# A change to a kernel

A Trainium2 kernel in Tile. Each change is traced through the code before it is run; then its result is given, and at the end why.

## The inputs

From the reference program:

~~~python
kernel_name = 'mk_adaln_ffn_d1_seqx_r4_cbbf86'
_drawn_inputs = setup_inputs
def setup_inputs(seed: int=0):
    np.random.seed(seed)
    _w = jnp.asarray
    def _rec_inputs():
        import jax
        import jax.numpy as jnp
        _rk = jax.random.key(seed)
        x = -7.109e-05 + 0.9999 * jax.random.normal(jax.random.fold_in(_rk, 1), (64, 64, 1024), jnp.float32)
        _lenS = 64 - jax.random.randint(jax.random.fold_in(_rk, 7), (64,), 0, max(1, 64 // 4) + 1, jnp.int32)
        _lenS2 = 64 - jax.random.randint(jax.random.fold_in(_rk, 8), (64,), 0, max(1, 64 // 4) + 1, jnp.int32)
        itok_B_0_15 = jax.random.randint(jax.random.fold_in(_rk, 11), (64,), 0, 16, jnp.int32)
        return (x, itok_B_0_15)
    x, itok_B_0_15 = _rec_inputs()
    def _L0_cond_setup():
        import jax, jax.numpy as jnp
        import numpy as np
        B, C, T = (64, 64, 1024)
        S, D = (16, 64)
        key = jax.random.key(seed)
        k1, k2, k3 = jax.random.split(key, 3)
        x = jax.random.normal(k1, (B, C, T), dtype=jnp.float32)
        condition = jax.random.randint(k2, (B,), 0, S, dtype=jnp.int64)
        bound = float(np.sqrt(6.0 / C))
        weights = jax.random.uniform(k3, (S, C, D), dtype=jnp.float32, minval=-bound, maxval=bound)
        return {'x': x, 'condition': condition, 'weights': weights}
    _L0_cond_all = _L0_cond_setup()
    _L0_cond_in = {k: v for k, v in _L0_cond_all.items() if k in ('weights',)}
    del _L0_cond_all
    def _L0_ffn_setup():
        import jax, jax.numpy as jnp
        import numpy as np
        NUM_EXPERTS = 4
        HIDDEN = 1024
        RANK = 8
        ALPHA = 8.0
        SCALE = ALPHA / RANK
        key = jax.random.key(seed)
        ks = jax.random.split(key, 6)
        B, T, H, E, R = (4, 1024, HIDDEN, NUM_EXPERTS, RANK)
        x = jax.random.normal(ks[0], (B, T, H), dtype=jnp.float32)
        W_up = jax.random.normal(ks[1], (H, H), dtype=jnp.float32) / np.sqrt(H)
        gate_w = jax.random.normal(ks[2], (E, H), dtype=jnp.float32) / np.sqrt(H)
        expert_bias = jnp.zeros((E,), dtype=jnp.float32)
        lora_A = jax.random.normal(ks[3], (E, R, H), dtype=jnp.float32) / np.sqrt(H)
        lora_B = jax.random.normal(ks[4], (E, H, R), dtype=jnp.float32) * 0.01
        return {'x': x, 'W_up': W_up, 'gate_w': gate_w, 'expert_bias': expert_bias, 'lora_A': lora_A, 'lora_B': lora_B}
    _L0_ffn_all = _L0_ffn_setup()
    _L0_ffn_in = {k: v for k, v in _L0_ffn_all.items() if k in ('W_up', 'gate_w', 'expert_bias', 'lora_A', 'lora_B')}
    del _L0_ffn_all
    return {'x': x, 'itok_B_0_15': itok_B_0_15, 'L0_cond_weights': _L0_cond_in['weights'], 'L0_ffn_W_up': _L0_ffn_in['W_up'], 'L0_ffn_gate_w': _L0_ffn_in['gate_w'], 'L0_ffn_expert_bias': _L0_ffn_in['expert_bias'], 'L0_ffn_lora_A': _L0_ffn_in['lora_A'], 'L0_ffn_lora_B': _L0_ffn_in['lora_B']}
def setup_inputs(seed=0):
    import zlib
    import numpy as np
    out = dict(_drawn_inputs(seed))
    spreads = {'L0_ffn_expert_bias': (0.0, 0.1)}
    factors = {}
    for name, (base, spread) in spreads.items():
        noise = np.random.default_rng([zlib.crc32(name.encode()), seed]).standard_normal(out[name].shape)
        drawn = base * np.exp(spread * noise) if base else spread * noise
        out[name] = jnp.asarray(drawn.astype(out[name].dtype))
    for name, factor in factors.items():
        out[name] = (out[name] * factor).astype(out[name].dtype)
    return out
~~~

## The kernel

This version passes the check below.

~~~python
from contextlib import ExitStack
import concourse.bass as bass
import concourse.tile as tile
from concourse import mybir
from concourse.masks import make_identity
from concourse._compat import with_exitstack
F32 = mybir.dt.float32
F32R = mybir.dt.float32r
BF16 = mybir.dt.bfloat16
I32 = mybir.dt.int32
ALU = mybir.AluOpType
AX = mybir.AxisListType
P = 128
KC = 8
KH = KC // 2
H = KC * P
E, R = 4, 8
ER = E * R
G = E + ER
NW = G + H
NB = NW // 2
CUT = 264
LEFT = 512 - CUT
COLS = ((0, 354), (354, 354), (708, 352))
WARM = 32
GATE = (("lg", E), ("mx", 1), ("sc", E), ("m2", 1), ("zm", ER))
HALVES = (slice(0, 64), slice(64, 128))
class InOrder:
    def __init__(self, tc, engine):
        self.tc, self.engine = tc, engine
    def __getattr__(self, name):
        fn = getattr(self.engine, name)
        return lambda *a, **k: self.tc.keep_in_program_order(fn(*a, **k))
@with_exitstack
def kernel_body(
    ctx: ExitStack,
    tc: tile.TileContext,
    x: bass.AP,
    xt: bass.AP,
    cond: bass.AP,
    cw: bass.AP,
    w: bass.AP,
    bias: bass.AP,
    lb: bass.AP,
    out: bass.AP,
):
    nc = tc.nc
    NP = x.shape[0]
    NG = NP // 2
    tensor, vector, scalar, pool = (
        InOrder(tc, e) for e in (nc.tensor, nc.vector, nc.scalar, nc.gpsimd)
    )
    cpool = ctx.enter_context(tc.tile_pool(name="const", bufs=1))
    xp = ctx.enter_context(tc.tile_pool(name="xhalf", bufs=6))
    ap = ctx.enter_context(tc.tile_pool(name="a", bufs=4))
    tp = ctx.enter_context(tc.tile_pool(name="t", bufs=10))
    up = ctx.enter_context(tc.tile_pool(name="u", bufs=2))
    yp = ctx.enter_context(tc.tile_pool(name="y", bufs=3))
    wsp = ctx.enter_context(tc.tile_pool(name="wsel", bufs=4))
    sp = ctx.enter_context(tc.tile_pool(name="small", bufs=2))
    psum = ctx.enter_context(tc.tile_pool(name="ps", bufs=1, space=bass.MemoryType.PSUM))
    BLOCKS = ("B11", "B21", "T1", "B22", "T2", "T3", "T4")
    wh = {b: cpool.tile([P, KH, NB], F32R, name=f"h{b}") for b in BLOCKS}
    wl = {b: cpool.tile([P, KH, NB], F32R, name=f"l{b}") for b in BLOCKS}
    raw, As, us, ys, wsel, zs, os_, ts = ({} for _ in range(8))
    def temp(name):
        return tp.tile([P, NB], F32, name=name, tag="t")
    def load_half(i, hf):
        t = raw[i, hf] = xp.tile([P, KH, P], F32, name="xh", tag="xh")
        nc.sync.dma_start(t, xt[i][:, KH * hf : KH * hf + KH])
    def sums(g, name):
        a, b = 2 * g, 2 * g + 1
        t = tp.tile([P, KH, P], F32, name=name, tag="t")
        f, one, two = {
            "S1": (pool.tensor_add, (b, 0), (b, 1)),
            "S2": (pool.tensor_sub, (g, "S1"), (a, 0)),
            "S3": (pool.tensor_sub, (a, 0), (b, 0)),
            "S4": (pool.tensor_sub, (a, 1), (g, "S2")),
        }[name]
        f(t, raw[one], raw[two])
        raw[g, name] = t
    def source(g, name):
        return {
            "A11": (2 * g, 0),
            "A12": (2 * g, 1),
            "A21": (2 * g + 1, 0),
            "A22": (2 * g + 1, 1),
        }.get(name, (g, name))
    def split_a(g, name, k=slice(0, KH)):
        if k.start == 0:
            As[g, name] = [ap.tile([P, KH, P], F32R, name=m, tag=m) for m in ("ah", "al")]
        h, lo = As[g, name]
        src = raw[source(g, name)]
        scalar.copy(h[:, k], src[:, k])
        vector.tensor_sub(lo[:, k], src[:, k], h[:, k].bitcast(F32))
    def load_b(q, k):
        t = raw[q, k] = temp("wraw")
        i, j = int(q[1]) - 1, int(q[2]) - 1
        nc.sync.dma_start(t, w[j][:, KH * i + k])
    def split_b(q, k):
        scalar.copy(wh[q][:, k], raw[q, k])
        vector.tensor_sub(wl[q][:, k], raw[q, k], wh[q][:, k].bitcast(F32))
    def sum_b(q, k, engine=pool):
        t = raw[q, k] = temp(q)
        f, one, two = {
            "T1": (engine.tensor_sub, "B12", "B11"),
            "T3": (engine.tensor_sub, "B22", "B12"),
            "T2": (engine.tensor_add, "T3", "B11"),
            "T4": (engine.tensor_sub, "B21", "T2"),
        }[q]
        f(t, raw[one, k], raw[two, k])
    def chain():
        return psum.tile([P, 1024], F32, name="c", tag="c", bufs=3)
    def product(c, g, a, b, first, hooks):
        h, lo = As[g, a]
        for k in range(KH):
            for o, n in ((c[:, LEFT:512], slice(0, CUT)), (c[:, 512 : LEFT + NB], slice(CUT, NB))):
                for m, (l, r) in enumerate(((h, wh[b]), (h, wl[b]), (lo, wh[b]))):
                    tensor.matmul(
                        o,
                        l[:, k],
                        r[:, k, n],
                        start=first and k == 0 and m == 0,
                        stop=k == KH - 1 and m == 2,
                        skip_group_check=True,
                    )
            for kk, fn, *args in hooks:
                if kk == k:
                    fn(*args)
    def body(c):
        return c[:, LEFT : LEFT + NB]
    def u_tiles(i):
        if i not in us:
            us[i] = [up.tile([P, NW], F32R, name=m, tag=m) for m in ("uh", "ul")]
        return us[i]
    def u_split(i, hf, src, engine):
        n = slice(NB * hf, NB * hf + NB)
        h, lo = u_tiles(i)
        scalar.copy(h[:, n], src)
        engine.tensor_sub(lo[:, n], src, h[:, n].bitcast(F32))
    def u_of(i, hf, c):
        u_split(i, hf, body(c), vector)
    def u_sum(i, hf, c, t):
        s = temp("usum")
        vector.tensor_add(s, body(c), t)
        u_split(i, hf, s, pool)
    def keep(key, c):
        t = ts[key] = temp("t")
        scalar.copy(t, body(c))
    def keep_sum(key, c, t):
        s = ts[key] = temp("t")
        vector.tensor_add(s, body(c), ts[t])
    def load_y(i):
        ys[i] = yp.tile([P, H], F32, name="y", tag="y")
        nc.sync.dma_start(ys[i], x[i])
    def load_cond(i):
        t = wsel[i] = wsp.tile([P, 64], F32, name="wsel")
        pool.indirect_dma_start(
            out=t,
            out_offset=None,
            in_=cw,
            in_offset=bass.IndirectOffsetOnAxis(ap=idx[:, i : i + 1], axis=0),
        )
    def split_cond(i):
        b, t = bd[i % len(bd)], wsel.pop(i)
        for p in HALVES:
            scalar.copy(b[p, 0, p], t[p])
            vector.tensor_sub(b[p, 1, p], t[p], b[p, 0, p].bitcast(F32))
    def place():
        return psum.tile([P, 512], F32, name="o", tag="o", bufs=2)
    def apply(i, j):
        c0, n = COLS[j]
        c = slice(c0, c0 + n)
        b = bd[i % len(bd)]
        uh, ul = us[i]
        o = os_[i, j] = place()
        for m, (l, r) in enumerate(((b[:, 0], uh), (b[:, 1], uh), (b[:, 0], ul))):
            tensor.matmul(
                o[:, :n], l, r[:, c], start=m == 0, stop=m == 2, skip_group_check=True
            )
    def ycols(j):
        c0, n = COLS[j]
        s = G if j == 0 else 0
        return slice(s, n), slice(c0 + s - G, c0 + n - G)
    def gate(i):
        q = os_[i, 0]
        t = {m: sp.tile([P, n], F32, name=m) for m, n in GATE}
        zs[i] = sp.tile([P, 3, ER], F32, name="z3")
        vector.tensor_add(t["lg"], q[:, :E], bias_sb)
        vector.reduce_max(t["mx"], t["lg"], AX.X)
        vector.scalar_tensor_tensor(t["sc"], t["lg"], t["mx"], rank, ALU.is_equal, ALU.mult)
        vector.reduce_max(t["m2"], t["sc"], AX.X)
        vector.scalar_tensor_tensor(
            t["zm"].rearrange("p (e r) -> p e r", e=E),
            t["sc"].unsqueeze(2).to_broadcast([P, E, R]),
            t["m2"],
            q[:, E:G].rearrange("p (e r) -> p e r", e=E),
            ALU.is_equal,
            ALU.mult,
        )
        vector.tensor_copy(zs[i], t["zm"].unsqueeze(1).to_broadcast([P, 3, ER]))
    def turn(i):
        zp = place()
        tensor.transpose(zp[: 3 * ER, :P], zs[i].rearrange("p a b -> p (a b)"), ident)
        zt = zs[i] = sp.tile([3 * ER, P], F32R, name="zt")
        scalar.copy(zt, zp[: 3 * ER, :P])
        p = slice(2 * ER, 3 * ER)
        vector.tensor_sub(zt[p], zp[p, :P], zt[p].bitcast(F32))
    def delta(i, j):
        s, d = ycols(j)
        tensor.matmul(
            os_[i, j][:, s], zs[i], b3[:, d], start=False, stop=True, skip_group_check=True
        )
    def evict(i, j):
        s, d = ycols(j)
        vector.tensor_add(ys[i][:, d], os_.pop((i, j))[:, s], ys[i][:, d])
    def finish(i, j):
        apply(i, j)
        delta(i, j)
        evict(i, j)
    def store(i):
        nc.sync.dma_start(out[i], ys.pop(i))
    warm = cpool.tile([P, P], BF16, name="warm")
    vector.memset(warm, 0.0)
    wps = place()
    for a in range(WARM):
        tensor.matmul(wps[:, :P], warm, warm, start=True, stop=True)
    for i in range(2):
        raw[i, 0] = xp.tile([P, KH, P], F32, name="xh", tag="xh")
    for k in range(KH):
        load_b("B11", k)
        for i in range(2):
            nc.sync.dma_start(raw[i, 0][:, k], xt[i][:, k])
        split_b("B11", k)
        split_a(0, "A11", slice(k, k + 1))
        split_a(0, "A21", slice(k, k + 1))
    cond_sb = cpool.tile([P, NP], I32, name="cond_sb")
    for hf, p in enumerate(HALVES):
        nc.sync.dma_start(cond_sb[p], cond[hf : hf + 1].to_broadcast([64, NP]))
    row = cpool.tile([P, 1], I32, name="row")
    for p in HALVES:
        pool.iota(row[p], pattern=[[0, 1]], base=0, channel_multiplier=1)
    rowf = cpool.tile([P, 1], F32, name="rowf")
    pool.tensor_copy(rowf, row)
    ident = cpool.tile([P, P], F32, name="ident")
    make_identity(nc, ident)
    bd = [cpool.tile([P, 2, P], F32R, name=f"bd{n}") for n in range(4)]
    for b in bd:
        pool.memset(b.bitcast(F32), 0.0)
    rank = cpool.tile([P, E], F32, name="rank")
    for e in range(E):
        pool.memset(rank[:, e : e + 1], float(E - e))
    bias_sb = cpool.tile([P, E], F32, name="bias_sb")
    pool.dma_start(bias_sb, bias.to_broadcast([P, E]))
    idx = cpool.tile([P, NP], I32, name="idx")
    pool.tensor_scalar(idx, cond_sb, 64.0, rowf, ALU.mult, ALU.add)
    for i in range(2):
        load_cond(i)
    for i in range(2):
        load_half(i, 1)
    for k in range(KH):
        load_b("B21", k)
    def first_t1(k):
        sum_b("T1", k, vector)
        split_b("T1", k)
        load_b("B22", k)
    def load_b3():
        b3f = yp.tile([3 * ER, H], F32, name="b3f", tag="y")
        for a in range(3):
            nc.sync.dma_start(b3f[ER * a : ER * a + ER], lb)
        scalar.copy(b3, b3f)
        p = slice(ER, 2 * ER)
        pool.tensor_sub(b3[p], b3f[p], b3[p].bitcast(F32))
    b3 = cpool.tile([3 * ER, H], F32R, name="b3")
    def load_more(k):
        for q in ("B22", "B12", "B11", "B21"):
            load_b(q, k)
    def more_b(k):
        sum_b("T3", k)
        sum_b("T2", k)
        sum_b("T4", k)
        for q in ("T2", "T3", "T4"):
            split_b(q, k)
    c1, c2 = chain(), chain()
    product(c1, 0, "A11", "B11", True, [(0, split_b, "B21", 0), (2, split_a, 0, "A12"), (3, split_b, "B21", 1)])
    keep("t1", c1)
    for k in range(KH):
        load_b("B12", k)
    product(c2, 0, "A21", "B11", True, [(0, split_b, "B21", 2), (1, split_b, "B21", 3), (2, split_a, 0, "A22"), (3, first_t1, 0)])
    keep("tq", c2)
    product(c1, 0, "A12", "B21", False, [(0, first_t1, 1), (2, first_t1, 2), (3, split_cond, 0)])
    u_of(0, 0, c1)
    for i in (3, 2):
        for hf in range(2):
            load_half(i, hf)
    product(c2, 0, "A22", "B21", False, [(0, first_t1, 3), (1, split_b, "B22", 0), (2, split_b, "B22", 1), (3, apply, 0, 0)])
    u_of(1, 0, c2)
    load_y(0)
    c3 = chain()
    product(c3, 0, "A11", "T1", True, [(0, gate, 0), (1, split_b, "B22", 2), (2, split_b, "B22", 3), (3, split_cond, 1)])
    load_b3()
    load_y(1)
    load_more(0)
    load_cond(2)
    product(c3, 0, "A12", "B22", False, [(0, turn, 0), (1, apply, 1, 0), (1, sums, 1, "S1"), (1, sums, 1, "S2"), (2, more_b, 0)])
    u_sum(0, 1, c3, ts["t1"])
    load_more(1)
    load_cond(3)
    c1 = chain()
    product(c1, 0, "A21", "T1", True, [(0, delta, 0, 0), (0, evict, 0, 0), (0, gate, 1), (1, more_b, 1)])
    load_more(2)
    product(c1, 0, "A22", "B22", False, [(0, turn, 1), (1, finish, 0, 1), (1, finish, 0, 2), (1, store, 0), (2, more_b, 2), (3, split_a, 1, "A11"), (3, delta, 1, 0), (3, evict, 1, 0)])
    u_sum(1, 1, c1, ts["tq"])
    load_more(3)
    def steps(g):
        a, b = 2 * g, 2 * g + 1
        last = g == NG - 1
        first = g == 1
        nxt = not last
        h = [[] for _ in range(7)]
        pa, pb = a - 2, a - 1
        def at(s, k, fn, *args):
            h[s].append((k, fn, *args))
        c = {}
        cp = chains.get(g - 1)
        if first:
            at(0, 0, more_b, 3)
            at(0, 1, split_a, g, "S2")
            at(0, 2, split_a, g, "S1")
            at(0, 3, finish, pb, 1)
            at(1, 0, finish, pb, 2)
            at(1, 0, store, pb)
            at(1, 2, sums, g, "S3")
            at(1, 2, sums, g, "S4")
        else:
            at(0, 0, split_a, g, "S1")
            at(0, 0, lambda: u_sum(pb, 0, cp["c2"], ts["t1"]))
            at(0, 1, turn, pa)
            at(0, 3, delta, pa, 0)
            at(1, 0, evict, pa, 0)
            at(1, 1, finish, pa, 1)
            at(1, 3, finish, pa, 2)
            at(1, 3, store, pa)
            at(2, 0, split_cond, pb)
            at(2, 1, apply, pb, 0)
            at(2, 2, gate, pb)
            at(3, 1, turn, pb)
            at(3, 3, delta, pb, 0)
            at(3, 3, evict, pb, 0)
            at(4, 1, finish, pb, 1)
            at(4, 2, finish, pb, 2)
            at(4, 2, store, pb)
        at(1, 0, lambda: keep("t1", c["c1"]))
        if not last:
            order = [("c1", "A11", "B11"), ("c2", "S2", "T2"), ("c3", "S1", "T1"), ("c1", "A12", "B21"), ("c2", "S3", "T3"), ("c3", "S4", "B22"), ("c2", "A22", "T4")]
            at(1, 1, split_a, g, "A12")
            at(2, 0, lambda: keep_sum("t6", c["c2"], "t1"))
            at(2, 1, split_a, g, "S3")
            at(3, 0, lambda: keep_sum("t5", c["c3"], "t1"))
            at(3, 1, split_a, g, "S4")
            at(4, 0, lambda: u_of(a, 0, c["c1"]))
            at(4, 1, split_a, g, "A22")
            at(5, 0, lambda: u_sum(b, 1, c["c2"], ts["t5"]))
            at(5, 0, split_cond, a)
            at(5, 2, apply, a, 0)
            at(6, 0, lambda: u_sum(a, 1, c["c3"], ts["t6"]))
            at(6, 1, gate, a)
            at(0, 3, load_half, b + 2, 0)
            at(0, 3, load_half, b + 2, 1)
            at(1, 3, load_half, a + 2, 0)
            at(1, 3, load_half, a + 2, 1)
            at(2, 1, load_cond, a + 2)
            at(2, 1, load_cond, b + 2)
            at(3, 1, sums, g + 1, "S1")
            at(3, 2, sums, g + 1, "S2")
            at(5, 1, split_a, g + 1, "A11")
            at(5, 3, sums, g + 1, "S3")
            at(6, 2, split_a, g + 1, "S2")
            at(6, 3, sums, g + 1, "S4")
        else:
            order = [("c1", "A11", "B11"), ("c2", "S2", "T2"), ("c1", "A12", "B21"), ("c2", "S3", "T3"), ("c3", "S1", "T1"), ("c2", "A22", "T4"), ("c3", "S4", "B22")]
            at(0, 1, split_a, g, "A12")
            at(1, 1, split_a, g, "S3")
            at(2, 0, lambda: keep_sum("t6", c["c2"], "t1"))
            at(3, 0, lambda: u_of(a, 0, c["c1"]))
            at(2, 2, split_a, g, "A22")
            at(3, 2, split_a, g, "S4")
            at(4, 0, lambda: keep_sum("t7", c["c2"], "t1"))
            at(4, 0, split_cond, a)
            at(4, 0, split_cond, b)
            at(4, 3, apply, a, 0)
            at(5, 0, lambda: u_sum(b, 1, c["c3"], ts["t7"]))
            at(5, 0, gate, a)
            at(5, 2, turn, a)
            at(5, 3, delta, a, 0)
            at(5, 3, evict, a, 0)
            at(6, 0, lambda: u_sum(b, 0, c["c2"], ts["t1"]))
            at(6, 3, apply, b, 0)
        at(3, 2, load_y, a)
        at(5, 2, load_y, b)
        if not last:
            pass
        chains[g] = c
        seen = set()
        for s, (n, l, r) in enumerate(order):
            if n not in seen:
                c[n] = chain()
            product(c[n], g, l, r, n not in seen, h[s])
            seen.add(n)
        if last:
            u_sum(a, 1, c["c3"], ts["t6"])
            gate(b)
            finish(a, 1)
            turn(b)
            delta(b, 0)
            evict(b, 0)
            finish(b, 1)
            finish(a, 2)
            store(a)
            finish(b, 2)
            store(b)
    chains = {}
    for g in range(1, NG):
        steps(g)
_OUTS = [((64, 64, 1024), 'float32')]
def kernel(**inputs):
    import numpy as _np
    import concourse.bacc as _bacc
    import concourse.tile as _tile
    from concourse import mybir as _mybir
    from concourse.bass_utils import run_bass_kernel_spmd as _run
    a = {n: _np.asarray(v) for n, v in inputs.items()}
    NP = 32
    x = a["x"].reshape(NP, P, KC * P)
    xt = x.reshape(NP, P, KC, P).transpose(0, 3, 2, 1)
    w = _np.concatenate(
        [a["L0_ffn_gate_w"], a["L0_ffn_lora_A"].reshape(ER, KC * P), a["L0_ffn_W_up"]]
    )
    w = w.T.reshape(KC, P, NW).transpose(1, 0, 2)
    arrays = {
        "x": x,
        "xt": xt,
        "cond": a["itok_B_0_15"].reshape(NP, 2).T,
        "cw": a["L0_cond_weights"].reshape(16 * 64, 64),
        **{f"w{j}": w[:, :, NB * j : NB * j + NB] for j in range(2)},
        "bias": a["L0_ffn_expert_bias"].reshape(1, E),
        "lb": a["L0_ffn_lora_B"].transpose(0, 2, 1).reshape(ER, KC * P),
    }
    arrays = {f"in_{n}_dram": _np.ascontiguousarray(v) for n, v in arrays.items()}
    nc = _bacc.Bacc("TRN2", target_bir_lowering=False, num_devices=1)
    args = {
        n: nc.dram_tensor(n, v.shape, _mybir.dt.from_np(v.dtype), kind="ExternalInput").ap()
        for n, v in arrays.items()
    }
    g = lambda n: args[f"in_{n}_dram"]
    y = nc.dram_tensor("out_0_dram", (NP, P, KC * P), F32, kind="ExternalOutput").ap()
    with _tile.TileContext(nc) as tc:
        kernel_body(
            tc, g("x"), g("xt"), g("cond"), g("cw"), [g("w0"), g("w1")], g("bias"), g("lb"), y
        )
    r = _run(nc, [arrays], core_ids=[0])
    return r.results[0]["out_0_dram"].reshape(64, 64, 1024)
~~~

## The check

Each version is built for the chip and then run in the instruction-level simulator with its race detector on. The run must end, and the outputs must be finite and agree with the reference within bounds. A version can fail by a data race, a semaphore race, a deadlock, NaN or inf, wrong values, a read of memory that it has not written, or a refusal by the build. The simulator fills memory that was never written with NaN and refuses most reads of bytes that still belong to an earlier tile. Tile gives a tile its slot at its first write; tiles of one tag take their slots in the order in which the code first writes them, while other ready work may be reordered; a deadlock over slots is found when the kernel is built.

## Change 1, to the kernel above

~~~diff
--- before.py
+++ after.py
@@ -72,10 +72,10 @@
         a, b = 2 * g, 2 * g + 1
         t = tp.tile([P, KH, P], F32, name=name, tag="t")
         f, one, two = {
-            "S1": (pool.tensor_add, (b, 0), (b, 1)),
-            "S2": (pool.tensor_sub, (g, "S1"), (a, 0)),
-            "S3": (pool.tensor_sub, (a, 0), (b, 0)),
-            "S4": (pool.tensor_sub, (a, 1), (g, "S2")),
+            "S1": (vector.tensor_add, (b, 0), (b, 1)),
+            "S2": (vector.tensor_sub, (g, "S1"), (a, 0)),
+            "S3": (vector.tensor_sub, (a, 0), (b, 0)),
+            "S4": (vector.tensor_sub, (a, 1), (g, "S2")),
         }[name]
         f(t, raw[one], raw[two])
         raw[g, name] = t
@@ -100,13 +100,13 @@
     def split_b(q, k):
         scalar.copy(wh[q][:, k], raw[q, k])
         vector.tensor_sub(wl[q][:, k], raw[q, k], wh[q][:, k].bitcast(F32))
-    def sum_b(q, k, engine=pool):
+    def sum_b(q, k):
         t = raw[q, k] = temp(q)
         f, one, two = {
-            "T1": (engine.tensor_sub, "B12", "B11"),
-            "T3": (engine.tensor_sub, "B22", "B12"),
-            "T2": (engine.tensor_add, "T3", "B11"),
-            "T4": (engine.tensor_sub, "B21", "T2"),
+            "T1": (vector.tensor_sub, "B12", "B11"),
+            "T3": (vector.tensor_sub, "B22", "B12"),
+            "T2": (vector.tensor_add, "T3", "B11"),
+            "T4": (vector.tensor_sub, "B21", "T2"),
         }[q]
         f(t, raw[one, k], raw[two, k])
     def chain():
@@ -133,17 +133,17 @@
         if i not in us:
             us[i] = [up.tile([P, NW], F32R, name=m, tag=m) for m in ("uh", "ul")]
         return us[i]
-    def u_split(i, hf, src, engine):
+    def u_split(i, hf, src):
         n = slice(NB * hf, NB * hf + NB)
         h, lo = u_tiles(i)
         scalar.copy(h[:, n], src)
-        engine.tensor_sub(lo[:, n], src, h[:, n].bitcast(F32))
+        vector.tensor_sub(lo[:, n], src, h[:, n].bitcast(F32))
     def u_of(i, hf, c):
-        u_split(i, hf, body(c), vector)
+        u_split(i, hf, body(c))
     def u_sum(i, hf, c, t):
         s = temp("usum")
         vector.tensor_add(s, body(c), t)
-        u_split(i, hf, s, pool)
+        u_split(i, hf, s)
     def keep(key, c):
         t = ts[key] = temp("t")
         scalar.copy(t, body(c))
@@ -166,7 +166,10 @@
         for p in HALVES:
             scalar.copy(b[p, 0, p], t[p])
             vector.tensor_sub(b[p, 1, p], t[p], b[p, 0, p].bitcast(F32))
+    wide = []
     def place():
+        if wide:
+            return chain()[:, :512]
         return psum.tile([P, 512], F32, name="o", tag="o", bufs=2)
     def apply(i, j):
         c0, n = COLS[j]
@@ -213,27 +216,37 @@
         )
     def evict(i, j):
         s, d = ycols(j)
-        vector.tensor_add(ys[i][:, d], os_.pop((i, j))[:, s], ys[i][:, d])
+        o = os_.pop((i, j))[:, s]
+        if i >= NP - 2:
+            vector.tensor_add(ys[i][:, d], o, ys[i][:, d])
+            return
+        if j == 0:
+            ys[i] = yp.tile([P, H], F32, name="y", tag="y")
+        scalar.copy(ys[i][:, d], o)
+        if j == 2:
+            pool.dma_start(ys[i], x[i], accum_op=ALU.add)
+            nc.sync.dma_start(out[i], ys.pop(i))
     def finish(i, j):
         apply(i, j)
         delta(i, j)
         evict(i, j)
-    def store(i):
-        nc.sync.dma_start(out[i], ys.pop(i))
     warm = cpool.tile([P, P], BF16, name="warm")
     vector.memset(warm, 0.0)
     wps = place()
     for a in range(WARM):
         tensor.matmul(wps[:, :P], warm, warm, start=True, stop=True)
-    for i in range(2):
-        raw[i, 0] = xp.tile([P, KH, P], F32, name="xh", tag="xh")
+    raw[0, 0] = xp.tile([P, KH, P], F32, name="xh", tag="xh")
     for k in range(KH):
         load_b("B11", k)
-        for i in range(2):
-            nc.sync.dma_start(raw[i, 0][:, k], xt[i][:, k])
+        nc.sync.dma_start(raw[0, 0][:, k], xt[0][:, k])
         split_b("B11", k)
         split_a(0, "A11", slice(k, k + 1))
-        split_a(0, "A21", slice(k, k + 1))
+    load_half(1, 0)
+    for k in range(KH):
+        load_b("B21", k)
+        if k == 0:
+            load_half(0, 1)
+    load_half(1, 1)
     cond_sb = cpool.tile([P, NP], I32, name="cond_sb")
     for hf, p in enumerate(HALVES):
         nc.sync.dma_start(cond_sb[p], cond[hf : hf + 1].to_broadcast([64, NP]))
@@ -254,174 +267,250 @@
     pool.dma_start(bias_sb, bias.to_broadcast([P, E]))
     idx = cpool.tile([P, NP], I32, name="idx")
     pool.tensor_scalar(idx, cond_sb, 64.0, rowf, ALU.mult, ALU.add)
-    for i in range(2):
+    for i in range(4):
         load_cond(i)
-    for i in range(2):
-        load_half(i, 1)
-    for k in range(KH):
-        load_b("B21", k)
-    def first_t1(k):
-        sum_b("T1", k, vector)
-        split_b("T1", k)
-        load_b("B22", k)
+    b3 = cpool.tile([3 * ER, H], F32R, name="b3")
     def load_b3():
         b3f = yp.tile([3 * ER, H], F32, name="b3f", tag="y")
         for a in range(3):
             nc.sync.dma_start(b3f[ER * a : ER * a + ER], lb)
-        scalar.copy(b3, b3f)
+        raw["b3"] = b3f
+    def split_b3():
+        scalar.copy(b3, raw["b3"])
         p = slice(ER, 2 * ER)
-        pool.tensor_sub(b3[p], b3f[p], b3[p].bitcast(F32))
-    b3 = cpool.tile([3 * ER, H], F32R, name="b3")
+        vector.tensor_sub(b3[p], raw["b3"][p], b3[p].bitcast(F32))
+    def make_t1(k):
+        sum_b("T1", k)
+        split_b("T1", k)
+        load_b("B22", k)
     def load_more(k):
         for q in ("B22", "B12", "B11", "B21"):
             load_b(q, k)
     def more_b(k):
         sum_b("T3", k)
         sum_b("T2", k)
+        split_b("T2", k)
+        split_b("T3", k)
         sum_b("T4", k)
-        for q in ("T2", "T3", "T4"):
-            split_b(q, k)
-    c1, c2 = chain(), chain()
-    product(c1, 0, "A11", "B11", True, [(0, split_b, "B21", 0), (2, split_a, 0, "A12"), (3, split_b, "B21", 1)])
-    keep("t1", c1)
-    for k in range(KH):
-        load_b("B12", k)
-    product(c2, 0, "A21", "B11", True, [(0, split_b, "B21", 2), (1, split_b, "B21", 3), (2, split_a, 0, "A22"), (3, first_t1, 0)])
-    keep("tq", c2)
-    product(c1, 0, "A12", "B21", False, [(0, first_t1, 1), (2, first_t1, 2), (3, split_cond, 0)])
-    u_of(0, 0, c1)
-    for i in (3, 2):
-        for hf in range(2):
-            load_half(i, hf)
-    product(c2, 0, "A22", "B21", False, [(0, first_t1, 3), (1, split_b, "B22", 0), (2, split_b, "B22", 1), (3, apply, 0, 0)])
-    u_of(1, 0, c2)
-    load_y(0)
-    c3 = chain()
-    product(c3, 0, "A11", "T1", True, [(0, gate, 0), (1, split_b, "B22", 2), (2, split_b, "B22", 3), (3, split_cond, 1)])
-    load_b3()
-    load_y(1)
-    load_more(0)
-    load_cond(2)
-    product(c3, 0, "A12", "B22", False, [(0, turn, 0), (1, apply, 1, 0), (1, sums, 1, "S1"), (1, sums, 1, "S2"), (2, more_b, 0)])
-    u_sum(0, 1, c3, ts["t1"])
-    load_more(1)
-    load_cond(3)
-    c1 = chain()
-    product(c1, 0, "A21", "T1", True, [(0, delta, 0, 0), (0, evict, 0, 0), (0, gate, 1), (1, more_b, 1)])
-    load_more(2)
-    product(c1, 0, "A22", "B22", False, [(0, turn, 1), (1, finish, 0, 1), (1, finish, 0, 2), (1, store, 0), (2, more_b, 2), (3, split_a, 1, "A11"), (3, delta, 1, 0), (3, evict, 1, 0)])
-    u_sum(1, 1, c1, ts["tq"])
-    load_more(3)
-    def steps(g):
+        split_b("T4", k)
+    def run(g, order, hooks, c):
+        for s, (n, l, r, first) in enumerate(order):
+            if first:
+                c[n] = chain()
+            for kk, fn, *args in hooks[s]:
+                if kk < 0:
+                    fn(*args)
+            product(c[n], g, l, r, first, hooks[s])
+    c = {}
+    def eight(g):
+        a, b = 2 * g, 2 * g + 1
+        h = [[] for _ in range(8)]
+        def at(s, k, fn, *args):
+            h[s].append((k, fn, *args))
+        at(1, -1, lambda: keep("t1", c["1"]))
+        at(2, -1, lambda: keep("tq", c["2"]))
+        at(3, -1, lambda: u_of(a, 0, c["1"]))
+        at(4, -1, lambda: u_of(b, 0, c["2"]))
+        at(6, -1, lambda: u_sum(a, 1, c["3"], ts["t1"]))
+        at(2, 3, split_cond, a)
+        at(3, 3, split_cond, b)
+        at(4, 2, apply, a, 0)
+        at(4, 2, gate, a)
+        at(5, 1, turn, a)
+        at(5, 3, delta, a, 0)
+        at(5, 3, evict, a, 0)
+        at(6, 0, apply, b, 0)
+        at(6, 0, gate, b)
+        at(6, 3, turn, b)
+        at(7, 1, delta, b, 0)
+        at(7, 1, evict, b, 0)
+        at(7, 2, finish, a, 1)
+        at(7, 3, finish, a, 2)
+        if g == 0:
+            at(0, 0, split_a, g, "A21")
+            at(0, 1, split_b, "B21", 0)
+            at(0, 1, split_b, "B21", 1)
+            at(0, 2, split_a, g, "A12")
+            at(0, 3, split_b, "B21", 2)
+            at(0, 3, split_b, "B21", 3)
+            for k in range(KH):
+                at(1, -1, load_b, "B12", k)
+            at(1, 0, split_a, g, "A22")
+            for k in range(3):
+                at(1, k + 1, make_t1, k)
+            at(2, 0, make_t1, 3)
+            at(2, 1, split_b, "B22", 0)
+            at(2, 2, split_b, "B22", 1)
+            for i in (2, 3):
+                at(2, 3, load_half, i, 0)
+            at(3, 0, split_b, "B22", 2)
+            at(3, 1, split_b, "B22", 3)
+            at(3, 2, load_b3)
+            at(3, 3, load_more, 0)
+            at(4, 0, split_b3)
+            for i in (2, 3):
+                at(4, 1, load_half, i, 1)
+            at(5, 2, more_b, 0)
+            at(5, 3, load_more, 1)
+            at(5, 3, split_a, g + 1, "A11")
+            at(6, 2, split_a, g + 1, "A21")
+            at(6, 2, more_b, 1)
+            at(6, 3, load_more, 2)
+            at(7, 0, split_a, g + 1, "A12")
+        else:
+            p = a - 1
+            at(0, -1, lambda: u_sum(p, 1, cs[g - 1]["1"], ts["tq"]))
+            at(0, 0, split_a, g, "A22")
+            at(0, 2, finish, p, 1)
+            at(0, 3, finish, p, 2)
+            at(0, 3, more_b, 2)
+            at(0, 3, load_more, 3)
+            at(2, 0, more_b, 3)
+            for i in (b + 2, a + 2):
+                at(2, 1, load_half, i, 0)
+                at(3, 1, load_half, i, 1)
+            at(4, 3, load_cond, a + 2)
+            at(4, 3, load_cond, b + 2)
+            at(5, 0, sums, g + 1, "S1")
+            at(5, 2, sums, g + 1, "S2")
+            at(5, 3, split_a, g + 1, "A11")
+            at(6, 1, split_a, g + 1, "S2")
+            at(6, 2, sums, g + 1, "S3")
+            at(7, 0, split_a, g + 1, "S1")
+            at(7, 3, sums, g + 1, "S4")
+        run(
+            g,
+            (
+                ("1", "A11", "B11", True),
+                ("2", "A21", "B11", True),
+                ("1", "A12", "B21", False),
+                ("2", "A22", "B21", False),
+                ("3", "A11", "T1", True),
+                ("3", "A12", "B22", False),
+                ("1", "A21", "T1", True),
+                ("1", "A22", "B22", False),
+            ),
+            h,
+            c,
+        )
+        cs[g] = dict(c)
+    def seven(g):
         a, b = 2 * g, 2 * g + 1
         last = g == NG - 1
-        first = g == 1
-        nxt = not last
         h = [[] for _ in range(7)]
         pa, pb = a - 2, a - 1
+        cp = cs[g - 1]
         def at(s, k, fn, *args):
             h[s].append((k, fn, *args))
-        c = {}
-        cp = chains.get(g - 1)
-        if first:
-            at(0, 0, more_b, 3)
-            at(0, 1, split_a, g, "S2")
-            at(0, 2, split_a, g, "S1")
-            at(0, 3, finish, pb, 1)
-            at(1, 0, finish, pb, 2)
-            at(1, 0, store, pb)
-            at(1, 2, sums, g, "S3")
-            at(1, 2, sums, g, "S4")
+        if g == 2:
+            at(0, -1, lambda: u_sum(pb, 1, cp["1"], ts["tq"]))
+            at(0, 2, finish, pb, 1)
+            at(0, 3, finish, pb, 2)
         else:
-            at(0, 0, split_a, g, "S1")
-            at(0, 0, lambda: u_sum(pb, 0, cp["c2"], ts["t1"]))
-            at(0, 1, turn, pa)
-            at(0, 3, delta, pa, 0)
-            at(1, 0, evict, pa, 0)
-            at(1, 1, finish, pa, 1)
-            at(1, 3, finish, pa, 2)
-            at(1, 3, store, pa)
-            at(2, 0, split_cond, pb)
-            at(2, 1, apply, pb, 0)
-            at(2, 2, gate, pb)
-            at(3, 1, turn, pb)
-            at(3, 3, delta, pb, 0)
-            at(3, 3, evict, pb, 0)
-            at(4, 1, finish, pb, 1)
-            at(4, 2, finish, pb, 2)
-            at(4, 2, store, pb)
-        at(1, 0, lambda: keep("t1", c["c1"]))
+            at(0, -1, lambda: u_sum(pb, 0, cp["2"], ts["t1"]))
+            at(0, 1, finish, pa, 1)
+            at(0, 3, finish, pa, 2)
+            at(1, 2, apply, pb, 0)
+            at(1, 2, gate, pb)
+            at(2, 2, turn, pb)
+            at(3, 2, delta, pb, 0)
+            at(3, 2, evict, pb, 0)
+            at(3, 3, finish, pb, 1)
+            at(4, 1, finish, pb, 2)
+        at(1, -1, lambda: keep("t1", c["1"]))
         if not last:
-            order = [("c1", "A11", "B11"), ("c2", "S2", "T2"), ("c3", "S1", "T1"), ("c1", "A12", "B21"), ("c2", "S3", "T3"), ("c3", "S4", "B22"), ("c2", "A22", "T4")]
-            at(1, 1, split_a, g, "A12")
-            at(2, 0, lambda: keep_sum("t6", c["c2"], "t1"))
+            order = (
+                ("1", "A11", "B11", True),
+                ("2", "S2", "T2", True),
+                ("3", "S1", "T1", True),
+                ("1", "A12", "B21", False),
+                ("2", "S3", "T3", False),
+                ("3", "S4", "B22", False),
+                ("2", "A22", "T4", False),
+            )
+            if g > 2:
+                at(0, 2, split_a, g, "S1")
+            at(1, 0, split_a, g, "A12")
+            at(2, 0, lambda: keep_sum("t6", c["2"], "t1"))
             at(2, 1, split_a, g, "S3")
-            at(3, 0, lambda: keep_sum("t5", c["c3"], "t1"))
+            at(2, 2, split_cond, a)
+            at(3, -1, lambda: keep_sum("t5", c["3"], "t1"))
+            at(3, 2, split_a, g, "S4")
+            at(4, -1, lambda: u_of(a, 0, c["1"]))
+            at(4, 2, split_a, g, "A22")
+            at(5, -1, lambda: u_sum(b, 1, c["2"], ts["t5"]))
+            at(5, 0, apply, a, 0)
+            at(5, 0, gate, a)
+            at(6, -1, lambda: u_sum(a, 1, c["3"], ts["t6"]))
+            at(6, 0, turn, a)
+            at(6, 2, delta, a, 0)
+            at(6, 2, evict, a, 0)
+            at(6, 3, split_cond, b)
+            for i in (b + 2, a + 2):
+                at(0, 0, load_half, i, 0)
+                at(1, 0, load_half, i, 1)
+            at(1, 3, load_cond, a + 2)
+            at(3, 1, load_cond, b + 2)
+            at(2, 3, sums, g + 1, "S1")
+            at(3, 3, sums, g + 1, "S2")
+            at(4, 3, sums, g + 1, "S3")
+            at(5, 2, split_a, g + 1, "A11")
+            at(6, 1, split_a, g + 1, "S2")
+            at(6, 3, sums, g + 1, "S4")
+            if g == NG - 2:
+                for i in (a + 2, b + 2):
+                    at(6, 0, load_y, i)
+        else:
+            order = (
+                ("1", "A11", "B11", True),
+                ("2", "S2", "T2", True),
+                ("1", "A12", "B21", False),
+                ("2", "S3", "T3", False),
+                ("3", "S1", "T1", True),
+                ("2", "A22", "T4", False),
+                ("3", "S4", "B22", False),
+            )
+            at(0, 2, split_a, g, "A12")
+            at(1, 0, split_a, g, "S3")
+            at(2, 0, lambda: keep_sum("t6", c["2"], "t1"))
+            at(2, 1, split_a, g, "S1")
+            at(2, 2, split_cond, a)
+            at(3, -1, lambda: u_of(a, 0, c["1"]))
+            at(3, 0, split_a, g, "A22")
             at(3, 1, split_a, g, "S4")
-            at(4, 0, lambda: u_of(a, 0, c["c1"]))
-            at(4, 1, split_a, g, "A22")
-            at(5, 0, lambda: u_sum(b, 1, c["c2"], ts["t5"]))
-            at(5, 0, split_cond, a)
-            at(5, 2, apply, a, 0)
-            at(6, 0, lambda: u_sum(a, 1, c["c3"], ts["t6"]))
-            at(6, 1, gate, a)
-            at(0, 3, load_half, b + 2, 0)
-            at(0, 3, load_half, b + 2, 1)
-            at(1, 3, load_half, a + 2, 0)
-            at(1, 3, load_half, a + 2, 1)
-            at(2, 1, load_cond, a + 2)
-            at(2, 1, load_cond, b + 2)
-            at(3, 1, sums, g + 1, "S1")
-            at(3, 2, sums, g + 1, "S2")
-            at(5, 1, split_a, g + 1, "A11")
-            at(5, 3, sums, g + 1, "S3")
-            at(6, 2, split_a, g + 1, "S2")
-            at(6, 3, sums, g + 1, "S4")
-        else:
-            order = [("c1", "A11", "B11"), ("c2", "S2", "T2"), ("c1", "A12", "B21"), ("c2", "S3", "T3"), ("c3", "S1", "T1"), ("c2", "A22", "T4"), ("c3", "S4", "B22")]
-            at(0, 1, split_a, g, "A12")
-            at(1, 1, split_a, g, "S3")
-            at(2, 0, lambda: keep_sum("t6", c["c2"], "t1"))
-            at(3, 0, lambda: u_of(a, 0, c["c1"]))
-            at(2, 2, split_a, g, "A22")
-            at(3, 2, split_a, g, "S4")
-            at(4, 0, lambda: keep_sum("t7", c["c2"], "t1"))
-            at(4, 0, split_cond, a)
-            at(4, 0, split_cond, b)
-            at(4, 3, apply, a, 0)
-            at(5, 0, lambda: u_sum(b, 1, c["c3"], ts["t7"]))
-            at(5, 0, gate, a)
-            at(5, 2, turn, a)
+            at(3, 1, split_cond, b)
+            at(4, -1, lambda: keep_sum("t7", c["2"], "t1"))
+            at(4, 2, apply, a, 0)
+            at(4, 2, gate, a)
+            at(5, -1, lambda: u_sum(b, 1, c["3"], ts["t7"]))
+            at(5, 1, turn, a)
             at(5, 3, delta, a, 0)
             at(5, 3, evict, a, 0)
-            at(6, 0, lambda: u_sum(b, 0, c["c2"], ts["t1"]))
+            at(6, -1, lambda: u_sum(b, 0, c["2"], ts["t1"]))
             at(6, 3, apply, b, 0)
-        at(3, 2, load_y, a)
-        at(5, 2, load_y, b)
-        if not last:
-            pass
-        chains[g] = c
-        seen = set()
-        for s, (n, l, r) in enumerate(order):
-            if n not in seen:
-                c[n] = chain()
-            product(c[n], g, l, r, n not in seen, h[s])
-            seen.add(n)
+        run(g, order, h, c)
+        cs[g] = dict(c)
         if last:
-            u_sum(a, 1, c["c3"], ts["t6"])
+            wide.append(True)
+            s = temp("usum")
+            vector.tensor_add(s, body(c["3"]), ts["t6"])
+            n = slice(NB, NW)
+            scalar.copy(us[a][0][:, n], s)
             gate(b)
-            finish(a, 1)
+            vector.tensor_sub(us[a][1][:, n], s, us[a][0][:, n].bitcast(F32))
             turn(b)
-            delta(b, 0)
-            evict(b, 0)
-            finish(b, 1)
-            finish(a, 2)
-            store(a)
-            finish(b, 2)
-            store(b)
-    chains = {}
-    for g in range(1, NG):
-        steps(g)
+            for i, j in ((b, 1), (b, 2), (a, 1), (a, 2)):
+                apply(i, j)
+            for i, j in ((b, 0), (b, 1), (b, 2), (a, 1), (a, 2)):
+                delta(i, j)
+                evict(i, j)
+                if j == 2:
+                    nc.sync.dma_start(out[i], ys[i])
+    cs = {}
+    for g in range(2):
+        eight(g)
+    for g in range(2, NG):
+        seven(g)
 _OUTS = [((64, 64, 1024), 'float32')]
 def kernel(**inputs):
     import numpy as _np
~~~

### Trace

1. Hunks in order.
- `sums`, `sum_b`, and `u_split` as `u_sum` calls it: adds and subs move from `pool` to `vector`; tag "t" (10 slots), tags "uh"/"ul" (2 each).
- `place`: with `wide` set it returns `chain()[:, :512]`, tag "c" (3 slots) instead of "o" (2).
- `evict`: for i < 30 it allocates `ys[i]`, copies PSUM by ScalarE, adds `x[i]` by an accumulating `pool.dma_start`, then stores; `store` is removed.
- Prologue: loads reordered; `load_cond` for 0..3; `b3` split in two hooks; `more_b` reordered.
- `run`, `eight` (groups 0, 1), `seven` (2..15): new hooks, k = -1 before a product; tags "ah"/"al" (4), "xh" (6), "y" (3), "wsel" (4).
- Tail: `wide.append(True)`, four applies, then deltas and evicts.

2. Legality. The Trainium skill, page "DMA: Bandwidth & Descriptors", puts accumulate on the GpSimd queue, and `pool.dma_start(ys[i], x[i], accum_op=ALU.add)` is issued there, fp32 to fp32. It warns about other accesses to the same bytes; the three `scalar.copy(ys[i][:, d], o)` and the store name the same tile, which Tile tracks. The columns from `ycols` are 0:318, 318:672, 672:1024, so all of `ys[i]` is written first. `vector.tensor_sub(b3[p], raw["b3"][p], ...)` has both inputs at partition 32. A hook with `kk < 0` never matches `kk == k` and runs once.

3. Tag "t" in `eight(0)`, live tiles. Prologue: B11 tiles 4, B21 tiles 4; B11 stays for `sum_b("T1")`. Step 0 splits all B21: 4 live. At (1,-1) `t1` makes 5, four B12 make 9. `make_t1(0)` takes the tenth for T1, frees B12_0, B11_0, T1_0 and loads B22_0: 8. After `make_t1(1)`, `(2)`: 6. `tq`: 7; `make_t1(3)`: 6. The B22 splits leave 2; `load_more(0)` 6; `more_b(0)` peaks at 8. In `eight(1)`, `load_more(3)` plus new `t1`, `tq` and `more_b(3)` peak at 8. The count fits.

4. Does tag "ah" hold? In `eight(0)`, A11, A21, A12, A22 fill four slots. A11 is last read by step 4, so the next A11 at (5,3) is free; A12 ends with step 5, so A21 at (6,2); A21 ends with step 6, so A12 at (7,0); A22 ends with step 7, so `eight(1)` (0,0). `eight(1)` splits A11, S2, S1 in the same steps, at (5,3), (6,1) and (7,0). In `seven` before the last group, g > 3 included, entry holds A11, S2; S1 at (0,2) is 3, A12 at (1,0) with A11 done is 3, and later splits stay at or under 4.

5. Tag "xh". Halves (0,0), (1,0), (0,1), (1,1) plus (2,0), (3,0) at (2,3) make at most 6; group 0's are freed by (1,0). `eight(1)` loads `(b + 2, a + 2)` = (5, 4), read by `sums` of group 2. In `seven(g)` at (0,0): (a,0) and (b,0) were last read by S3 and the A11 split in the previous group; (a,1), (b,1) are live, plus two new: 4. At (1,0), `split_a` A12 frees (a,1) and two loads give 5.

6. Tags "uh"/"ul". `us[a]` is first written at (4,-1) of `seven`; `us[pa]` ended at (0,3), `us[pb]` runs to (4,1). `us[b]` comes at (5,-1), after `finish(pb, 2)`. `u_sum(pb, 0, cp["2"], ts["t1"])` at (0,-1) precedes `keep("t1")` at (1,-1), so it reads the previous P1, and `apply(pb, 0)` at (1,2) follows it. The combinations P1+P6+P5+P3, P1+P6+P7+P5 and P1+P6+P7+P2-type match the old table: `t6` at (2,0) after chain 2's first product, `t5` at (3,-1), `u_sum(b, 1)` before the T4 product.

7. Tag "c" in the loop. `run` calls `chain()` before the -1 hooks; `at(0, -1, ...)` reads `cp`, the saved dict, so no fresh tile is read. At step 0 of `seven` for g > 2, old "1" was freed at (4,-1) and old "3" at (6,-1), old "2" at (0,-1). In `eight` step 6 the new "1" takes the slot freed at (3,-1).

8. Tag "o" in `seven`. `finish(pa, 1)`, `(pa, 2)` open and close. `apply(pb, 0)` (1,2) holds one slot, `turn(pb)` (2,2) the second briefly, evict at (3,2). `apply(a, 0)` (5,0), `turn` (6,0), evict (6,2). `delta` with `start=False` lands on columns whose bits the `apply` set in that bank; a transpose goes to the other bank. `bd[i % 4]`: `split_cond(a)` overwrites the block of a-4, long done.

9. Tag "y". `b3f` lives (3,2) to (4,0). In `seven(14)` at (6,0), `load_y(30)`, `load_y(31)` take two slots; `ys[27]` was stored after (4,1), `ys[26]` earlier. `evict(28, 0)` at (6,2) takes the third. Does `ys[29]` get one? It is first written at (3,2) of `seven(15)`; `ys[28]` is released by the store following (0,3). That store waits only on earlier work, so the slot comes. `ys[30]`, `ys[31]` are loaded before `vector.tensor_add` in `evict` reads them.

10. Tail, tag "c", `bufs=3`. `c["1"]` was last read at (3,-1), `c["2"]` at (6,-1), `c["3"]` by `vector.tensor_add(s, body(c["3"]), ts["t6"])`. With `wide` set, `turn(b)` takes one slot for `zp`, released after `scalar.copy(zt, ...)` and the `tensor_sub`. Then `for i, j in ((b, 1), (b, 2), (a, 1), (a, 2)): apply(i, j)` calls `place()` four times, each now `chain()`. `os_[31, 1]`, `os_[31, 2]`, `os_[30, 1]` take the three slots. The two "o" slots are out of reach, since `if wide:` returns first.

11. Can `apply(30, 2)` get a slot? One frees only after `evict(31, 1)`, `evict(31, 2)` or `evict(30, 1)`, each reading its tile after `delta` writes it. Every `delta` is a `tensor.matmul` written after the apply loop, and `tensor` is wrapped by `InOrder`, which calls `keep_in_program_order`. So the first matmul of `apply(30, 2)` waits for a slot, the slot waits for `evict(31, 1)`, that waits for `delta(31, 1)`, and `delta(31, 1)` stands behind `apply(30, 2)` on TensorE. `delta(31, 0)` and `evict(31, 0)` touch only an "o" tile and free nothing of "c". The cycle closes on itself.

12. Rest of the tail. `scalar.copy(us[a][0][:, n], s)` and the `tensor_sub` write columns 530:1060 of `us[30]` before `apply(30, 1)`, which reads 354:708. `zs[30]` and `zs[31]` use the two "zt" slots. `out[31]` and `out[30]` are stored at j == 2, after all three evicts.

13. Weighing. Steps 2 to 9 found slot counts that fit and operands that are legal; the accumulating DMA is the remaining softer risk and would be met only at run time. Step 11 is certain on every schedule: four live tiles of tag "c" against three slots, with the releasing matmuls kept behind the fourth allocation. A deadlock over slots is found at build, before any run, so this version is expected to fail as a deadlock.

Verdict before the run: it deadlocks (chance of passing: 4 in 100).

### Result

The version deadlocked.

~~~text
DeadlockException: Deadlock detected!
Tile c_5611 (needed by I-5612, InstMatmult from kernel.py::33) is waiting for a slot of tag 'c' (without tag= or offset=, a tile's tag is its name) of pool 'ps' (bufs=3); all of that tag's slots are held by c_5599, c_5603, c_5607.
If the tiles on a line above must be live at the same time, raise bufs= for their tag or give some of them another tag.
  line 546, in kernel: with _tile.TileContext(nc) as tc:
~~~

## Trying a fix

Step 11 found this: c_5599, c_5603 and c_5607 are the results of `apply` for (31, 1), (31, 2) and (30, 1), holding all `bufs=3`; c_5612 is that of (30, 2). Its first matmul must come after `evict(31, 1)`, leaving the other three applies early.

~~~diff
--- before.py
+++ after.py
@@ -500,9 +500,11 @@
             vector.tensor_sub(us[a][1][:, n], s, us[a][0][:, n].bitcast(F32))
             turn(b)
-            for i, j in ((b, 1), (b, 2), (a, 1), (a, 2)):
+            for i, j in ((b, 1), (b, 2), (a, 1)):
                 apply(i, j)
             for i, j in ((b, 0), (b, 1), (b, 2), (a, 1), (a, 2)):
                 delta(i, j)
                 evict(i, j)
+                if (i, j) == (b, 1):
+                    apply(a, 2)
                 if j == 2:
                     nc.sync.dma_start(out[i], ys[i])
~~~

At `apply(30, 2)` the tile of (31, 1) has been written by its delta and read by its evict, both earlier in their queues, so three slots of "c" suffice. Its own delta and evict still follow, and no PSUM space is added. The remaining risk is a fault hidden behind the build, chiefly at the accumulating DMA into `ys[i]` or in the reordered hooks; their order and sums recount correctly. Chance of passing: 88 in 100.

The patched version passed the check.

The run confirms that one eviction before `apply(a, 2)` is enough; the patched version was not run on a chip. The patch cures the slot cycle, giving up the fourth apply's place ahead of all deltas. "c_5612" is wrong: the tile is c_5611 and the matmul I-5612. "must come after `evict(31, 1)`" is too strong: with the order of the deltas changed, the evict of any one of the three tiles would free a slot, and in the "o" slot free beside `os_[31, 0]` the fourth apply would need no evict before it.

## Why change 1 failed

Tiles of one tag that must be live together cannot outnumber its `bufs`, and on a program-ordered engine the instructions that lead to the releases must not all stand behind the one that waits for a slot. The rule comes from `chain()`, `InOrder` and the message. Before the change, `place()` always used tag "o", and each tail `finish` ran apply, delta and evict before the next apply.

On a chip. The build stops while the instructions are being ordered, so no program exists and nothing reaches a chip.

The trace in hindsight. Steps 10 and 11 decided it and hold. Step 3 counts one too many in both peaks of 8. In `more_b(0)` and `more_b(3)` four loaded B tiles, `t1`, `tq` and T3 make 7, and the B22 and B12 tiles have no reader after T3, so they are free before T2 is written. `more_b(1)` at (6,2) of `eight(0)` is left uncounted and peaks at 6. The conclusion that the count fits stands. Step 4's entry count misses `seven(2)`, which also holds S1, split at (7,0) of `eight(1)`; that makes three, still within four. Step 6's label "P1+P6+P7+P2-type" is wrong: the fourth term of that sum is the product of A22 and T4, while the product of A12 and B21 goes only into chain "1". The positions that steps 6 and 8 give for `us[a]` and `apply(a, 0)` miss the last group: in `seven(15)`, `us[30]` is first written at (3,-1), and `apply(30, 0)`, its turn and its evict stand at (4,2), (5,1) and (5,3). There too at most two tiles of each of those tags are live. The patched version moves only `apply(a, 2)` in the tail, so its pass settles the slot counts of steps 3 to 9 and the accumulating DMA for the check.

To carry over. When a change redirects allocations to another pool tag or groups the producers ahead of their consumers on a program-ordered engine, count the tiles of that tag live before the first release against `bufs`, and check whether the releasing instruction stands behind the allocation that waits.
